# A change to a kernel

A Trainium2 kernel in raw Bass for eight cores. Each change is traced through the code before it is run; then its result is given, and at the end why.

## The kernel

This version passes the check below. Parts that the changes do not touch are left out, as marked.

~~~python
from contextlib import ExitStack
import numpy as np
import concourse.bass as bass
from concourse import mybir
F32 = mybir.dt.float32
F16 = mybir.dt.float16
BF16 = mybir.dt.bfloat16
ALU = mybir.AluOpType
ACT = mybir.ActivationFunctionType
AX = mybir.AxisListType
P = 128
CORES = 8
BY_BATCH = ("x", "ctx_512")
SLOTS = 4
HALF = SLOTS // 2
D = 256
DC = D // P
FF = 1024
FC = FF // P
LAT = 64
H0, HD0 = 16, 16
H1, KV1, HD1 = 32, 8, 8
HX, KX, QX, RX = 16, 128, 192, 64
QH = QX // 2
NKEY = 1444
NCH = 12
KP = -(-NKEY // NCH)
LASTK = NKEY - (KP - 1) * NCH
EPS = 1e-5
MAGIC = 12582912.0
QMAX, QMIN = 32767.0, -32768.0
ACT_SCALE = 0.1
PART1 = 4 * HD1
NEG = -1.0e30
HPB = 4
VROWS = P // HPB
SUM_ROW = HD0
NPIECE = 3
UH = 4
UNITS = HX // UH
PAIRS = NCH // 2
CPIECE = NCH // NPIECE
FRONT = (["xT0", "qk0", "v0", "kv_x0", "out_a0", "ln1", "xT1", "q_x0"]
         + [("x0", r, half) for r in range(H0 // HPB) for half in ("scores", "turn", "values")] + ["x0_pause", ("x0", H0 // HPB, "last")]
         + ["oT1", "out_x0", "ln2", "xT2", "hid_a", "hid_pause", "hid_b", "out_f0", "ln3", "normed", "quant_x",
            "quant_xT", "qkv1", "rope", "low1", "qT1", "kT1", "kT1_pause"]
         + [("a1", r, half) for r in range(H1 // HPB) for half in ("scores", "turn", "values")] + ["a1_pause", ("a1", H1 // HPB, "last")]
         + ["quant_o", "quant_oT", "out_a1"])
LAG = 1
LONG_LAG = 3
GROW = "hid_a"
SHRINK = "quant_xT"
STARTS = [t for t, stage in enumerate(FRONT) if not isinstance(stage, tuple) or stage[2] == "turn" or stage[1:] == (0, "scores")]
GROUPS = [FRONT[lo:hi] for lo, hi in zip(STARTS, STARTS[1:] + [len(FRONT)])]
def group_of(stage):
    return next(g for g, group in enumerate(GROUPS) if stage in group)
def lag_of(g):
    grown = max(0, g - group_of(GROW) + 1)
    shrunk = max(0, g - group_of(SHRINK) + 1)
    return max(LAG, min(LONG_LAG, LAG + grown) - shrunk)
def front_order():
    taken = 0
    for g in range(len(GROUPS)):
        for stage in GROUPS[g]:
            for j in range(HALF):
                yield stage, j
        while taken < g + 1 - lag_of(g):
            for stage in GROUPS[taken]:
                for j in range(HALF, SLOTS):
                    yield stage, j
            taken += 1
LATE = [stage for group in GROUPS[len(GROUPS) - LAG:] for stage in group]
def chunk_keys(c):
    return KP if c < LASTK else KP - 1
def chunk_at(c):
    return c * KP if c < LASTK else LASTK * KP + (c - LASTK) * (KP - 1)
def shape_constants(T):
    ident = np.eye(P, dtype=np.float32)
    causal = np.where(np.tril(np.ones((T, T), bool)), 0.0, NEG).astype(np.float32)
    def heads_of_rows(width):
        return (np.arange(P)[:, None] // width == np.arange(P // width)[None, :]).astype(np.float32)
    def picked(hd):
        picks = np.zeros((P, HPB, hd + 1), np.float32)
        for h in range(HPB):
            for d in range(hd):
                picks[h * VROWS + d, h, d] = 1.0
            picks[h * VROWS + SUM_ROW, h, hd] = 1.0
        return picks
# ... lines 89 to 91 left out
    cos1 = np.tile(np.concatenate([c, c], 1), (1, H1 + KV1)).astype(np.float32)
    sin1 = np.tile(np.concatenate([-s, s], 1), (1, H1 + KV1)).astype(np.float32)
# ... lines 94 to 101 left out
def decoder_kernel(nc, a):
    B, T, _ = a["x"].shape
    assert B == SLOTS and T <= P and HPB * T <= 512
    UQ = UH * T
    HU = UQ // 2
    with ExitStack() as ctx:
        def sb(name, shape, dt=F32):
            return ctx.enter_context(nc.sbuf_tensor(name, shape, dt))
        sems = {}
        def sem(name):
            if name not in sems:
                sems[name] = ctx.enter_context(nc.semaphore(name))
            return sems[name]
        ident = sb("ident_sb", [P, P])
        ident_b = sb("ident_b", [P, P], BF16)
        ident_h = sb("ident_h", [P, P], F16)
        ident_m = sb("ident_m", [P, P], F16)
        ones = sb("ones", [P, P])
        mhalf = sb("mhalf", [P, 1])
        eps = sb("eps", [P, 1])
# ... lines 122 to 142 left out
        NQKV = (H1 + 2 * KV1) * HD1
# ... lines 144 to 149 left out
        def per_slot(name, shape, dt=F32):
            return [sb(f"{name}{j}", shape, dt) for j in range(SLOTS)]
# ... lines 152 to 166 left out
        out_raw = per_slot("out_raw", [T, HPB * (HD0 + 1)])
        score_room = sb("scores", [P, SLOTS, HPB * T])
        scores = [score_room[0:T, j].rearrange("t (h k) -> t h k", h=HPB) for j in range(SLOTS)]
        rowmax = per_slot("rowmax", [T, HPB])
        rowsum = per_slot("rowsum", [T, HPB])
# ... lines 172 to 186 left out
        kblock1 = [b[:].bitcast(F16)[:, :, :, 0:T] for b in kblock]
        normed = attn
        x, y, xTx = xf, attn, xT
        xstat = per_slot("xstat", [T, 16])
# ... lines 191 to 214 left out
        def part(rows, *shape):
            n = int(np.prod(shape))
            at = used[0]
            used[0] += n
            views = [r[0:rows, at:at + n] for r in room]
            if len(shape) == 2:
                views = [w.rearrange("p (a b) -> p a b", a=shape[0]) for w in views]
            return views
# ... lines 223 to 229 left out
        qrkr = part(QH, 2, LAT)
        cqk = part(KX, LAT)
        psum = ctx.enter_context(nc.psum_tensor("psum", [P, 8, 512], F32))
        SCORE = (0, 1)
        ACC = 2
        WORK = (3, 4, 5, 6, 7)
        LATE_BANKS = (5, 6, 7)
        front_bank = [psum[:, b, :] for b in (0, 5, 6, 7)]
        PVC = HPB * T
        def group_keys(j):
            return rot[j][:, H1 * HD1:].rearrange("t (g d) -> t g d", g=KV1).unsqueeze(2)\
                .broadcast_to([T, KV1, H1 // KV1, HD1])
        block = ctx.enter_context(nc.Block())
        table_loads = [(rows0, a["rows0"]), (rows1, a["rows1"]), (picks0, a["picks0"]), (picks1, a["picks1"]), (causal, a["causal"])]
        a0_loads = [(b_a0, a["a0_biases"]), (w_a0_all, a["a0_weights"]), (bo, a["L0_attn_bo"])]
        a1_loads = [(w_qkv, a["L1_attn_w_qkv"].rearrange("(c p) e -> p c e", p=P)),
                    (w_out, a["L1_attn_w_out"].rearrange("(c p) e -> p c e", p=P))]
        x0_loads = [(w_x0kv, a["L0_xattn_Wkv_expand"]),
                    (w_x0q, a["L0_xattn_Wq"].rearrange("(c p) e -> p c e", p=P)),
                    (w_x0o, a["L0_xattn_Wout"].rearrange("(c p) e -> p c e", p=P))]
        f0_loads = [(w_f0a, a["L0_ffn_W1"].rearrange("(c p) e -> p c e", p=P)),
                    (w_f0b, a["L0_ffn_W2"].rearrange("(c p) e -> p c e", p=P))]
        rotary_loads = [(cosx, a["cosx"]), (sinx, a["sinx"]), (cos1, a["cos1"]), (sin1, a["sin1"]),
                        (w_norm, a["L1_attn_w_norm"].to_broadcast([T, D]))]
        late_loads = [(w_f1g[:], a["L1_ffn_w_gate"].rearrange("(c p) e -> p c e", p=P)),
                      (w_f1u, a["L1_ffn_w_up"].rearrange("(c p) e -> p c e", p=P)),
                      (w_f1d[:], a["L1_ffn_w_down"].rearrange("(c p) e -> p c e", p=P))]
        ROTATE_AT = [FRONT[FRONT.index(first) + n] for first in (("x0", H0 // HPB - 1, "turn"), ("a1", 0, "turn"))
                     for n in range(4)]
        ROTATE_STEPS = range(6, 30, 3)
        ROUND_AT = "hid_b"
        PREP_FROM = "ln3"
        PREP_TO = "out_a1"
        PREP_SLOTS = (1, 3)
        prep_points = [(stage, j) for stage, j in front_order() if j in PREP_SLOTS
                       and FRONT.index(PREP_FROM) <= FRONT.index(stage) < FRONT.index(PREP_TO)]
        PREPARE = {prep_points[n * len(prep_points) // (3 * HX)]: n for n in range(3 * HX)}
        assert len(PREPARE) == 3 * HX
        def half_sem(name, j):
            return sem(f"{name}_{'ab'[j // HALF]}")
        def need(eng, name, j, r=0, R=1):
            eng.wait_ge(sem(name), j * R + r + 1)
        step_count = {"vector_step": 0, "pool_step": 0}
        def after_step(eng, name):
            step_count[name] += 1
            eng.wait_ge(sem(name), step_count[name])
        def need_round(eng, name, j, r, R):
            eng.wait_ge(half_sem(name, j), r * HALF + j % HALF + 1)
        EARLY_KEYS = {(("a1", 2 * n, "values"), SLOTS - 1): n for n in range(NPIECE)}
        EARLY_BANKS = (2, 4)
        def early_bank(n):
            return psum[:, EARLY_BANKS[n % len(EARLY_BANKS)], :]
        NORMS = ("ln1", "ln2", "ln3", "ln4")
        XNORMS = ("ln5", "final")
        def need_nth(eng, name, j, tag, tags):
            if tags is XNORMS:
                eng.wait_ge(sem(name), norm_order.index((tag, j, 0)) + 1)
            else:
                eng.wait_ge(half_sem(name, j), tags.index(tag) * HALF + j % HALF + 1)
        def norm_sem(name, j):
            return sem(name) if name.startswith("xnorm") else half_sem(name, j)
        NU = SLOTS * UNITS
        NPAIR = NU * PAIRS
        SUM_OPS = PAIRS
        def added(g):
            U, p = divmod(g, PAIRS)
            return U * SUM_OPS + max(p, 1)
        EARLY_HEADS = HX // 2 // UNITS * (UNITS - 1)
        MAXIMA = UH // 2 * NPIECE
        MAX_AT = (0, 1, 3, 4, MAXIMA, MAXIMA, MAXIMA)
        def maxima_of(U, lo, hi):
            return [("max", U, k) for k in range(lo, hi)]
        FFN = [("gate", 0), ("up", 0), ("gate", 1), ("up", 1)]
        def between(U, p):
            uses = []
            j, u = divmod(U, UNITS)
            if U + 1 < NU:
                uses += [maxima_of(U + 1, k, k + 1) for k in range(MAX_AT[p], MAX_AT[p + 1])]
            if p == 3 and u == 0 and j > 0:
                uses.append([("out", j - 1, 0)])
            if u == 1 and j > 0 and p == 0:
                uses.append([("flip", j - 1, 0)])
            if u == 1 and 0 < j < SLOTS - 1 and 0 < p <= len(FFN):
                uses.append([(FFN[p - 1][0], j - 1, FFN[p - 1][1])])
            if u == 2 and 0 < j < SLOTS - 1 and p == 1:
                uses.append([("down", j - 1, 0)])
            if u == UNITS - 2 and 1 <= p <= NPIECE and j < SLOTS - 1:
                uses.append([("keys", j + 1, p - 1)])
            if p == 0 and u == UNITS - 2 and j + 1 < SLOTS:
                uses.append([("turn", j + 1, 0)])
            return uses
        def unit_items(g):
            U, p = divmod(g, PAIRS)
            j, u = divmod(U, UNITS)
            uses = between(U, p)
            chunks = [("chunk", n, 0) for n in (2 * g + 2, 2 * g + 3) if n < NU * NCH]
            late = [("out_begin", j, 0)] if g == NPAIR - 2 else []
            if g in ROTATE_STEPS:
# ... lines 328 to 330 left out
            if p < PAIRS - 1:
                first, second, rest = uses[0] if uses else [], uses[1] if len(uses) > 1 else [], \
                    [use for group in uses[2:] for use in group]
                items = chunks[:1] + first + chunks[1:] + second + pairs
                items += [("sums", U - 1, 0)] if p == 1 and U >= 1 else []
                items += rest + late
            else:
                items = [("row", U + 1, 0)] if U + 1 < NU else []
                items += [("query", U + 2, 0)] if U + 2 < NU else []
                items += pairs + chunks[:1] + [("context", U, 0)] + chunks[1:] + everything + late
            if j > 0 and (u, p) in NORM_AT and (j < SLOTS - 1 or u == 0):
                items.append((NORM_AT[u, p], j - 1, 0))
            return items
        NORM_AT = {(0, 3): "ln5", (0, 4): "ln5_end", (2, 1): "final", (2, 3): "final_end"}
        def opening():
            late = [("front", j, stage) for stage in LATE for j in range(HALF, SLOTS)]
            ends = [("front_end", j, 0) for j in range(SLOTS)]
            return ends[:1] + [("turn", 0, 0)] + late + [("query", 0, 0)] + ends[1:] \
                + maxima_of(0, 0, MAXIMA) + [("row", 0, 0), ("query", 1, 0)] \
                + [("chunk", 0, 0), ("chunk", 1, 0)]
        def tail():
            i, j = SLOTS - 2, SLOTS - 1
            return [("sums", NU - 1, 0), ("gate", i, 0), ("up", i, 0), ("out", j, 0), ("ln5", j, 0), ("gate", i, 1),
                    ("up", i, 1), ("ln5_end", j, 0), ("flip", j, 0), ("down", i, 0), ("gate", j, 0), ("final", i, 0),
                    ("up", j, 0), ("final_end", i, 0), ("gate", j, 1), ("up", j, 1), ("down", j, 0), ("final", j, 0),
                    ("final_end", j, 0)]
        ITEMS = opening() + [x for g in range(NPAIR) for x in unit_items(g)] + tail()
        norm_order = [item for item in ITEMS if item[0] in XNORMS]
        USES = ("keys", "query", "max", "row", "sums", "out", "flip", "gate", "up", "down", "turn")
        numbers = {x: n for n, x in enumerate(x for x in ITEMS if x[0] in USES and x[:2] != ("turn", 0))}
        BY_ACT = ("row", "turn", "flip")
        act_count = {x: n + 1 for n, x in enumerate(x for x in numbers if x[0] in BY_ACT)}
        dve_count = {x: n + 1 for n, x in enumerate(x for x in numbers if x[0] not in BY_ACT)}
        def released(eng, item):
            if item in act_count:
                eng.wait_ge(sem("act_read"), act_count[item])
            else:
                eng.wait_ge(sem("dve_read"), dve_count[item])
        switch = ITEMS.index(("front_end", SLOTS - 1, 0))
        before, last_in, bank_of, first_use = {}, {}, {}, {}
        held = None
        for at, item in enumerate(ITEMS):
            if item in numbers and item not in bank_of or item[0] == "out_begin":
                free = [b for b in WORK if b != held and (at > switch or b not in LATE_BANKS)]
                banks = [(b, b + 1) for b in free if b + 1 in free] if item[0] == "max" else [(b,) for b in free]
                banks = min(banks, key=lambda both: (max(last_in.get(b, (-1,))[0] for b in both), both))
# ... lines 377 to 383 left out
        def work_bank(item):
            banks = bank_of[item]
            return psum[:, banks[0]:banks[-1] + 1, :] if len(banks) > 1 else psum[:, banks[0], :]
        @block.sync
        def _(sp):
# ... lines 389 to 391 left out
            def load(pairs, name):
                for dst, src in pairs:
                    sp.dma_start(dst[:], src).then_inc(sem(name), 16)
            load(a0_loads, "a0_weights")
            load(table_loads, "tables")
            load(a1_loads, "a1_weights")
            load(x0_loads, "x0_weights")
            def load_head(h):
                i = h % 2
                if h >= 2:
                    sp.wait_ge(sem("head_weights_used"), h - 1)
                for dst, src in ((w128_h[i], a["head_w128"][h]), (w96_h[i], a["head_w96"][h]), (w64_h[i], a["head_w64"][h])):
                    sp.dma_start(dst, src).then_inc(sem(f"head_weights{i}"), 16)
            for h in range(2):
                load_head(h)
            load(f0_loads, "f0_weights")
            load(rotary_loads, "rotary")
            sp.wait_ge(sem("tables_set"), 1)
            full = (KP - 1) * NCH
            for j in range(SLOTS):
                sp.dma_start(ctx_tok[j][0:KP - 1, :, :], a["ctx_512"][j, 0:full, :].rearrange("(p c) d -> p c d", c=NCH))\
                    .then_inc(sem("ctx_in"), 16)
                sp.dma_start(ctx_tok[j][KP - 1:KP, 0:LASTK, :], a["ctx_512"][j, full:NKEY, :]
                             .rearrange("(p c) d -> p c d", c=LASTK)).then_inc(sem("ctx_in"), 16)
            for h in range(2, HX):
                load_head(h)
            for j in (HALF - 1, SLOTS - 1):
                need(sp, "out_f0", j)
            for dst, src in late_loads:
                sp.dma_start(dst, src).then_inc(sem("late_weights"), 16)
            for j in range(SLOTS):
                need(sp, "final", j)
                sp.dma_start(a["out"][j], y[j][:]).then_inc(sem("stored"), 16)
            sp.wait_ge(sem("stored"), 16 * B)
        @block.tensor
        def _(pe):
            def mm(out, lhsT, rhs, start=True, stop=True):
                return nc.tensor.matmul(out, lhsT, rhs, start=start, stop=stop)
            pe.wait_ge(sem("constants_set"), 1)
            pe.wait_ge(sem("x_in"), 48)
            def prepare_head(n):
                h, third = divmod(n, 3)
                i = h % 2
                at = h % 2 * LAT
                if third == 0:
                    pe.wait_ge(sem(f"head_weights{i}"), 16 * 3 * (h // 2 + 1))
                    if h >= 1:
                        pe.wait_ge(sem("head_stored"), h)
                    for c in range(2):
                        last = mm(psum[0:QH, 1, c * LAT:(c + 1) * LAT], qrT_h[i][:, c * QH:(c + 1) * QH], krT_h[i])
                    last.then_inc(sem("qrkr"), 1)
                elif third == 1:
                    mm(psum[at:at + LAT, 3, 0:D], kckv_h[i], woT_h[i])
                    pe.wait_ge(sem("qrkr_sb"), h + 1)
                    for c in range(2):
                        last = mm(psum[0:KX, 1, 2 * LAT:3 * LAT], kcqT_h[i][:, c, :], qrkr[i][:, c, :], c == 0, c == 1)
                    last.then_inc(sem("cqk"), 1)
                else:
                    pe.wait_ge(sem("cqk_sb"), h + 1)
                    for c in range(DC):
                        last = mm(psum[:, 3, D + c * LAT:D + (c + 1) * LAT], wq_h[i][:, c * P:(c + 1) * P], cqk[i])
                    last.then_inc(sem("head_weights_used"), 1)
            def flip(out, src, dtype=F32):
                for c in range(DC):
                    last = nc.tensor.transpose(out[:, c * T:(c + 1) * T], src[:, c * P:(c + 1) * P],
                                               (ident if dtype == F32 else ident_b)[0:T, 0:T])
                return last
            def project(out, lhsT, rhs, chunks):
                for c in range(chunks):
                    last = mm(out, lhsT[:, c, :], rhs[:, c, :], c == 0, c == chunks - 1)
                return last
            def feature_major(out, w, src, cols):
                for n, m in enumerate(cols):
                    for c in range(DC):
                        last = mm(out[:, n * T:(n + 1) * T], w[:, c, m * P:(m + 1) * P], src[:, c, :],
                                  c == 0, c == DC - 1)
                return last
            def attention_round(j, stage):
                tag, r, half = stage
                heads, groups, hd, picks = (H0, H0, HD0, picks0) if tag == "x0" else (H1, KV1, HD1, picks1)
                R = heads // HPB
                bank = front_bank[j]
                if half == "scores":
                    if r == 0:
                        need(pe, "x0_qT" if tag == "x0" else "kT1_sb", j)
# ... lines 477 to 479 left out
                    need_round(pe, tag + "_kblock", j, r, R)
                    mm(bank[0:T, 0:HPB * T], ident_b[0:T, 0:T], mask[:], True, False)
                    if tag == "x0":
                        last = mm(bank[0:T, 0:HPB * T], qT[j][:, r // (P // HD0 // HPB), :],
                                  kblock[j][:, r % 2, :, :], False, True)
                    else:
                        last = mm(bank[0:T, 0:HPB * T], qpartsT[j][:, r, :], kblock1[j][:, r % 2, :, :], False, True)
                    last.then_inc(half_sem(tag + "_scores", j), 1)
                elif half == "values":
# ... lines 489 to 491 left out
                    for h in range(HPB):
                        last = mm(bank[h * VROWS:(h + 1) * VROWS, PVC:PVC + T], vaug[j][:, (r * HPB + h) * groups // heads, :],
                                  probsT[j][:, h, :])
                    last.then_inc(half_sem(tag + "_values", j), 1)
                else:
                    if half == "turn":
                        need_round(pe, tag + "_shifted", j, r, R)
                        for h in range(HPB):
                            last = nc.tensor.transpose(bank[0:T, h * T:(h + 1) * T], scores[j][:, h, :],
                                                       ident[0:T, 0:T])
                    if r > 0:
                        need_round(pe, tag + "_outT", j, r - 1, R)
                        last = mm(bank[0:T, PVC:PVC + HPB * (hd + 1)], outT[j], picks[:].rearrange("p h d -> p (h d)"))
                    last.then_inc(half_sem(tag + "_turned", j), 1)
            def front(j, stage):
# ... lines 507 to 509 left out
                elif stage == "xT0":
                    mm(bank[0:LAT, DC * T:(DC + 1) * T], ctx_head[:, j, :], ident[0:T, 0:T])
                    flip(bank, xf[j]).then_inc(sem("xT0"), 1)
                elif stage == "qk0":
# ... lines 514 to 520 left out
                elif stage == "kv_x0":
                    need(pe, "phi_v", j, 1, 2)
                    pe.wait_ge(sem("x0_weights"), 16 * len(x0_loads))
                    for m in range(DC):
                        mm(bank[:, m * T:(m + 1) * T], w_x0kv[:, m * P:(m + 1) * P], ctx_headT[j][:])
                    mm(bank[0:T, DC * T:DC * T + D], ctx_headT[j][:], w_x0kv[:, D:2 * D]).then_inc(sem("kv_x0"), 1)
                elif stage == "out_a0":
                    need(pe, "context0", j)
                    need(pe, "x0_v", j)
                    mm(bank[0:T, 0:D], ones[0:1, 0:T], bo[0:1, :], True, False)
                    for c in range(DC):
                        last = mm(bank[0:T, 0:D], kv0[j][:, c, :], w_a0["Wo"][:, c, :], False, c == DC - 1)
                    last.then_inc(sem("out_a0"), 1)
                elif stage == "xT1":
# ... lines 535 to 557 left out
                elif stage == "out_f0":
                    need(pe, "gelu", j)
                    project(bank[0:T, 0:D], hid[j], w_f0b, FC).then_inc(sem("out_f0"), 1)
                elif stage == "quant_xT":
                    need(pe, "quant_x", j)
                    flip(bank.bitcast(BF16), quant[j], BF16).then_inc(sem("quant_xT"), 1)
                elif stage == "qkv1":
                    need(pe, "quant_xT_sb", j)
                    project(bank[0:T, 0:NQKV], quantT[j], w_qkv_i, DC).then_inc(sem("qkv1"), 1)
                elif stage in ("qT1", "kT1"):
                    need(pe, "low1", j)
                    if stage == "kT1":
                        need(pe, "qT1_sb", j)
                    src = (qparts if stage == "qT1" else kparts)[j][:].rearrange("t h s d -> t (h s d)")
                    for r in range(H1 // HPB):
                        last = nc.tensor.transpose(bank.bitcast(F16)[:, r * T:(r + 1) * T],
                                                   src[:, r * P:(r + 1) * P], ident_h[0:T, 0:T])
                    last.then_inc(sem(stage), 1)
                elif stage == "quant_oT":
                    need(pe, "quant_o", j)
                    flip(bank.bitcast(BF16), quant[j], BF16).then_inc(sem("quant_oT"), 1)
                elif stage == "out_a1":
                    need(pe, "quant_oT_sb", j)
                    project(bank[0:T, 0:D], quantT[j], w_out_i, DC).then_inc(sem("out_a1"), 1)
            def project_heads(out, j, first, end):
                pe.wait_ge(sem("unit_out"), j * UNITS + end * UNITS // (HX // 2))
                for h in range(first, end):
                    last = mm(out[0:T, 0:D], ctxn[h // UH][:, h % UH * T:(h % UH + 1) * T], out_w[:, h, :],
                              h == 0, h == HX // 2 - 1)
                return last
            def turn_keys(out, j, k):
                for c in range(k * CPIECE, (k + 1) * CPIECE):
                    K, at = chunk_keys(c), chunk_at(c) - chunk_at(k * CPIECE)
                    last = nc.tensor.transpose(out[0:LAT, at:at + K], key[j][0:K, c, :], ident[0:K, 0:K])
                return last
            def early_keys(k):
                need(pe, "keys_rotated", 0)
                if k >= len(EARLY_BANKS):
                    pe.wait_ge(sem("early_low"), k - len(EARLY_BANKS) + 1)
                turn_keys(early_bank(k), 0, k).then_inc(sem("early_keys"), 1)
            def take(item):
                for last in before[item]:
                    released(pe, last)
                if any(b in LATE_BANKS for b in first_use[item]):
                    need(pe, "ln4", SLOTS - 1)
                return work_bank(item)
            def score_chunk(n):
                U, c = divmod(n, NCH)
                j = U // UNITS
                if c == 0:
                    need(pe, "key_ones", j)
                    pe.wait_ge(sem("q_again"), U + 1)
                    released(pe, ("row", U, 0))
                if n >= len(SCORE):
                    pe.wait_ge(sem("chunk_exp"), n - len(SCORE) + 1)
                K, at = chunk_keys(c), chunk_at(c)
                out = psum[0:K, SCORE[n % len(SCORE)], 0:UQ]
                mm(out, keyT_hi[j][:, at:at + K], q_hl[U % 2][:], True, False)
                mm(out, keyT_lo[j][:, at:at + K], q_hm[U % 2][:], False, True).then_inc(sem("chunk_scores"), 1)
            def value_pair(g):
                U, p = divmod(g, PAIRS)
                pe.wait_ge(sem("chunk_exp"), (2 * g + 2))
                if p == 0 and U >= 1:
                    pe.wait_ge(sem("context_copied"), U)
                for s in range(2):
                    c = 2 * p + s
                    K = chunk_keys(c)
                    for half in range(2):
                        last = mm(psum[half * LAT:(half + 1) * LAT, ACC, 0:HU], key[U // UNITS][0:K, c, :],
                                  prob[g % 4][0:K, s, half * HU:(half + 1) * HU], c == 0, c == NCH - 1)
                last.then_inc(sem("pairs_used"), 1)
            def walk(items):
                for item in items:
                    what, i, k = item
                    if item == ("out", SLOTS - 1, 0):
                        out = work_bank(item)
                    elif item in numbers:
                        out = take(item)
                    if what == "front":
                        front(i, k)
                    elif what == "out_begin":
                        project_heads(take(("out", i, 0)), i, 0, EARLY_HEADS)
                    elif what == "chunk":
                        score_chunk(i)
                    elif what == "pair":
                        value_pair(i)
                    elif what == "turn":
                        need(pe, "ln4", i)
                        if i == 0:
                            flip(front_bank[0], x[i]).then_inc(sem("xT4"), 1)
                        else:
                            flip(out, x[i]).then_inc(sem("work_ready"), 1)
                    elif what == "keys":
                        need(pe, "keys_rotated", i)
                        turn_keys(out, i, k).then_inc(sem("work_ready"), 1)
                    elif what == "query":
                        j, u = divmod(i, UNITS)
                        if u < 2 and j == 0:
                            need(pe, "xT4_sb", j)
                        elif u < 2:
                            released(pe, ("turn", j, 0))
                        for pair in range(UH // 2):
                            h = u * UH + 2 * pair
                            for c in range(DC):
                                last = mm(out[:, pair * T:(pair + 1) * T],
                                          score_w[:, c, h:h + 2, :].rearrange("p h l -> p (h l)"),
                                          xTx[j][:, c, :], c == 0, c == DC - 1)
                        last.then_inc(sem("work_ready"), 1)
                    elif what == "max":
                        j = i // UNITS
                        if k == 0:
                            released(pe, ("query", i, 0))
                        heads, piece = k // NPIECE, k % NPIECE
                        lo, hi = chunk_at(piece * CPIECE), chunk_at((piece + 1) * CPIECE)
                        for s in range(2):
                            h = 2 * heads + s
                            last = mm(out[0:T, s, 0:hi - lo], q_hl[i % 2][:, h * T:(h + 1) * T], keyT_hi[j][:, lo:hi])
                        last.then_inc(sem("work_ready"), 1)
                    elif what == "row":
                        pe.wait_ge(sem("umax"), (i + 1))
                        for h in range(UH):
                            last = mm(out[LAT:LAT + 1, h * T:(h + 1) * T], umax[:, h:h + 1], ident_m[0:T, 0:T])
                        last.then_inc(sem("work_ready"), 1)
                    elif what == "sums":
                        if i < NU - 1:
                            pe.wait_ge(sem("prob_sum"), (i + 1) * SUM_OPS)
                            parts = [ptotal]
                        else:
                            pe.wait_ge(sem("prob_sum"), i * SUM_OPS + PAIRS - 2)
                            pe.wait_ge(sem("chunk_exp"), 2 * NPAIR)
                            parts = [psums[:, 0], psums[:, 1], prob[(NPAIR - 1) % 4][:, 0], prob[(NPAIR - 1) % 4][:, 1]]
                        for n, part_of in enumerate(parts):
                            K = KP if n < 2 else chunk_keys(NCH - 1)
                            for half in range(2):
                                last = mm(out[half * LAT:(half + 1) * LAT, 0:HU], ones[0:K, 0:LAT],
                                          part_of[0:K, half * HU:(half + 1) * HU], n == 0, n == len(parts) - 1)
                        last.then_inc(sem("work_ready"), 1)
                    elif what == "out":
                        project_heads(out, i, EARLY_HEADS if i == SLOTS - 1 else 0, HX // 2).then_inc(sem("work_ready"), 1)
                    elif what == "flip":
                        need(pe, "ln5", i)
                        flip(out, y[i]).then_inc(sem("work_ready"), 1)
                    elif what in ("gate", "up"):
                        released(pe, ("flip", i, 0))
                        pe.wait_ge(sem("late_weights"), 16 * len(late_loads))
                        feature_major(out, w_f1g if what == "gate" else w_f1u, xTf, range(k * HPB, (k + 1) * HPB))\
                            .then_inc(sem("work_ready"), 1)
                    elif what == "down":
                        for c in range(FC):
                            if c % HPB == 0:
                                released(pe, ("up", i, c // HPB))
                            last = mm(out[0:T, 0:D], fhid[:, c // HPB, c % HPB * T:(c % HPB + 1) * T], w_f1d[:, c, :],
                                      c == 0, c == FC - 1)
                        last.then_inc(sem("work_ready"), 1)
            for stage, j in front_order():
                if (stage, j) == (ROUND_AT, 0):
                    pe.wait_ge(sem("wabs"), 1)
                    mm(psum[:, 3, 0:2], ones[:], wstat[:, 0:2]).then_inc(sem("wabs_sum"), 1)
                front(j, stage)
                if (stage, j) in PREPARE:
                    prepare_head(PREPARE[stage, j])
                if (stage, j) in EARLY_KEYS:
                    early_keys(EARLY_KEYS[stage, j])
            pe.wait_ge(sem("head_stored"), HX)
            walk(ITEMS)
        @block.scalar
        def _(act):
            def run(out, in_, func=ACT.Copy, **kw):
                return nc.scalar.activation(out, in_, func, **kw)
            def measure_weights():
                act.wait_ge(sem("a1_weights"), 16 * len(a1_loads))
                run(wtmp, w_qkv[:], ACT.Abs, accum_out=wstat[:, 0:1]).then_inc(sem("wabs_qkv"), 1)
                act.wait_ge(sem("wabs_qkv"), 1)
                run(wtmp[:, :, 0:D], w_out[:], ACT.Abs, accum_out=wstat[:, 1:2]).then_inc(sem("wabs"), 1)
            def prepare_head(n):
                h, third = divmod(n, 3)
                i = h % 2
                at = h % 2 * LAT
                if third == 0:
                    act.wait_ge(sem("qrkr"), h + 1)
                    run(qrkr[i].rearrange("p c d -> p (c d)"), psum[0:QH, 1, 0:2 * LAT]).then_inc(sem("qrkr_sb"), 1)
                elif third == 1:
                    act.wait_ge(sem("cqk"), h + 1)
                    run(cqk[i], psum[:, 1, 2 * LAT:3 * LAT]).then_inc(sem("cqk_sb"), 1)
                else:
                    if h == 0:
                        act.wait_ge(sem("wround"), 6)
                    act.wait_ge(sem("head_weights_used"), h + 1)
                    run(out_w[at:at + LAT, h // UH * 2 + h % UH // 2, :], psum[at:at + LAT, 3, 0:D])
                    run(score_w[:, :, h, :], psum[:, 3, D:D + DC * LAT].rearrange("p (c d) -> p c d", c=DC))\
                        .then_inc(sem("head_stored"), 1)
            def two(src):
                return src[:, 0:DC * T].rearrange("p (c t) -> p c t", c=DC)
            def front(j, stage):
                bank = front_bank[j]
                if isinstance(stage, tuple):
                    tag, r, half = stage
                    R, hd = (H0 // HPB, HD0) if tag == "x0" else (H1 // HPB, HD1)
                    if half == "values":
                        need_round(act, tag + "_values", j, r, R)
                        run(outT[j], bank[:, PVC:PVC + T]).then_inc(half_sem(tag + "_outT", j), 1)
                    elif half != "scores":
                        need_round(act, tag + "_turned", j, r, R + 1)
                        if half == "turn":
# ... lines 762 to 790 left out
                elif stage == "hid_b":
                    if j % 2 == 1:
                        for i in (j - 1, j):
                            need(act, "grid", i)
                            run(hid[i][:], hid[i][:], ACT.Gelu_apprx_tanh).then_inc(sem("gelu"), 1)
                elif stage == "normed":
                    need(act, "ln3", j)
                    run(normed[j][:], xf[j][:], ACT.Square, accum_out=stat[j][:, 10:11]).then_inc(sem("squares"), 1)
                elif stage in ("quant_xT", "quant_oT"):
                    need(act, stage, j)
                    run(quantT[j][:], two(bank.bitcast(BF16))).then_inc(sem(stage + "_sb"), 1)
                elif stage == "rope":
                    need(act, "rotated", j)
                    q = rot[j][:, 0:H1 * HD1].rearrange("t (h d) -> t h d", d=HD1)
# ... lines 805 to 808 left out
                    last.then_inc(sem("high1"), 1)
                elif stage == "qT1":
                    need(act, "qT1", j)
                    run(qpartsT[j][:], bank.bitcast(F16)[:, 0:H1 // HPB * T].rearrange("p (r t) -> p r t", t=T))\
                        .then_inc(sem("qT1_sb"), 1)
            def copy_keys(j, k, w):
                lo, hi = chunk_at(k * CPIECE), chunk_at((k + 1) * CPIECE)
                run(keyT_hi[j][0:LAT, lo:hi], w[0:LAT, 0:hi - lo])
                run(keyT_hi[j][LAT:P, lo:hi], w[0:LAT, 0:hi - lo]).then_inc(sem("key_again"), 1)
            def early_keys(k):
                need(act, "a1_v", 0)
                act.wait_ge(sem("early_keys"), k + 1)
                copy_keys(0, k, early_bank(k))
            def exp_chunk(n):
                g, s = divmod(n, 2)
                act.wait_ge(sem("chunk_scores"), (n + 1))
                if g >= 4:
                    act.wait_ge(sem("pairs_used"), (g - 3))
                    act.wait_ge(sem("prob_sum"), added(g - 4))
                K = chunk_keys(n % NCH)
                run(prob[g % 4][0:K, s, :], psum[0:K, SCORE[n % len(SCORE)], 0:UQ], ACT.Exp).then_inc(sem("chunk_exp"), 1)
            def walk(items):
                for item in items:
                    what, i, k = item
                    if what == "front":
                        front(i, k)
                    elif what == "chunk":
                        exp_chunk(i)
                    elif what == "context":
                        act.wait_ge(sem("pairs_used"), (i + 1) * PAIRS)
                        u = i % UNITS
                        run(ctxn[u // 2][:, u % 2 * HU:(u % 2 + 1) * HU], psum[:, ACC, 0:HU]).then_inc(sem("context_copied"), 1)
                    elif item == ("turn", 0, 0):
                        act.wait_ge(sem("xT4"), 1)
                        run(xTx[0][:], two(front_bank[0])).then_inc(sem("xT4_sb"), 1)
                    elif what in ("turn", "keys", "query", "flip", "gate", "row"):
                        act.wait_ge(sem("work_ready"), numbers[item] + 1)
                        w = work_bank(item)
                        if what == "turn":
                            run(xTx[i][:], two(w)).then_inc(sem("act_read"), 1)
                        elif what == "row":
                            run(q_hm[i % 2][LAT:LAT + 1, :], w[LAT:LAT + 1, 0:UQ]).then_inc(sem("act_read"), 1)
                        elif what == "keys":
# ... lines 852 to 871 left out
        def _(dve):
            V = nc.vector
            dve.wait_ge(sem("x_in"), 48)
            dve.wait_ge(sem("tables"), 16 * len(table_loads))
            V.tensor_copy(ident_b[:], ident[:])
            V.tensor_copy(ident_h[:], ident[:])
            V.tensor_scalar(ident_m[:], ident[:], -1.0, None, ALU.mult)
            V.tensor_copy(mask[:], causal[:].unsqueeze(1).broadcast_to([T, HPB, T])).then_inc(sem("tables_made"), 1)
            def round_weights():
                dve.wait_ge(sem("wabs_sum"), 1)
                V.tensor_scalar(wstat[:, 2:3], psum[:, 3, 0:1], 1.0 / (D * NQKV), EPS, ALU.mult, ALU.max)
                V.tensor_scalar(wstat[:, 3:4], psum[:, 3, 1:2], 1.0 / (D * D), EPS, ALU.mult, ALU.max)\
                    .then_inc(sem("wscale"), 1)
                dve.wait_ge(sem("wscale"), 1)
# ... lines 886 to 897 left out
            def variance(j, tag, tags, name, t, st):
                V.bn_stats(st[:, 0:6], t[:]).then_inc(sem("vector_step"), 1)
                after_step(dve, "vector_step")
                V.bn_aggr(st[:, 6:8], st[:, 0:6]).then_inc(norm_sem(name + "_var", j), 1)
            def normalise(j, tag, tags, name, out, t, st):
                need_nth(dve, name + "_rstd", j, tag, tags)
                V.tensor_scalar(out[:], t[:], st[:, 6:7], st[:, 9:10], ALU.subtract, ALU.mult).then_inc(sem(tag), 1)
            def residual(j, ready, tag):
                need(dve, ready, j)
                V.tensor_tensor(xf[j][:], front_bank[j][0:T, 0:D], xf[j][:], ALU.add).then_inc(sem("vector_step"), 1)
                after_step(dve, "vector_step")
                variance(j, tag, NORMS, "norm", xf[j], stat[j])
            def attention_round(j, stage):
                tag, r, half = stage
                heads, hd = (H0, HD0) if tag == "x0" else (H1, HD1)
                R = heads // HPB
                bank = front_bank[j]
                raw = bank[0:T, 0:HPB * T].rearrange("p (h t) -> p h t", h=HPB)
                if half == "scores":
                    need_round(dve, tag + "_scores", j, r, R)
                    V.tensor_reduce(rowmax[j][:], raw, AX.X, ALU.max).then_inc(sem("vector_step"), 1)
                    after_step(dve, "vector_step")
                    V.tensor_tensor(scores[j][:], raw, rowmax[j][:].unsqueeze(2).broadcast_to([T, HPB, T]),
                                    ALU.subtract).then_inc(half_sem(tag + "_shifted", j), 1)
                elif half != "turn" and r > 0:
                    need_round(dve, tag + "_kept", j, r - 1, R)
                    sums = out_raw[j][:, 0:HPB * (hd + 1)].rearrange("p (h d) -> p h d", h=HPB)
# ... lines 925 to 950 left out
            def front(j, stage):
# ... lines 952 to 958 left out
                elif stage == "v0":
# ... lines 960 to 966 left out
                    for c in range(DC):
                        last = V.tensor_tensor_scan(expq[j][:, 0, c, :], ones[:, 0:T], kv0[j][:, c, :], 0.0,
                                                    ALU.mult, ALU.add)
                    last.then_inc(sem("vector_step"), 1)
# ... lines 971 to 978 left out
                elif stage == "out_f0":
                    residual(j, "out_f0", "ln3")
                elif stage in ("ln1", "ln2", "ln3"):
                    normalise(j, stage, NORMS, "norm", xf[j], xf[j], stat[j])
                elif stage in ("hid_a", "hid_b"):
# ... lines 984 to 988 left out
                    if half:
# ... lines 990 to 993 left out
                        V.tensor_scalar(hid[j][:], hid[j][:], MAGIC, ACT_SCALE, ALU.subtract, ALU.mult)\
                            .then_inc(sem("grid"), 1)
                elif stage == "quant_x":
                    need(dve, "rms", j)
                    dve.wait_ge(sem("rotary"), 16 * len(rotary_loads))
                    scaled = V.scalar_tensor_tensor(out=normed[j][:], in0=xf[j][:], scalar=stat[j][:, 13:14],
                                                    in1=w_norm[:], op0=ALU.mult, op1=ALU.mult)
                    if j % HALF == HALF - 1:
                        scaled.then_inc(sem("vector_step"), 1)
                        after_step(dve, "vector_step")
                        quantise((j - 1, j), normed, 6, "quant_x")
                elif stage == "qkv1":
                    need(dve, "qkv1", j)
                    V.tensor_scalar(qkv[j][:], bank[0:T, 0:NQKV], stat[j][:, 11:12], None, ALU.mult)\
                        .then_inc(sem("qkv1_sb"), 1)
                elif stage == "rope":
                    need(dve, "rot_sin", j)
                    n = (H1 + KV1) * HD1
                    V.tensor_tensor(qkv[j][:, 0:n], qkv[j][:, 0:n], cos1[:], ALU.mult).then_inc(sem("vector_step"), 1)
                    after_step(dve, "vector_step")
                    V.tensor_tensor(rot[j][:], rot[j][:], qkv[j][:, 0:n], ALU.add).then_inc(sem("rotated"), 1)
                elif stage == "low1":
                    need(dve, "high1", j)
                    q = rot[j][:, 0:H1 * HD1].rearrange("t (h d) -> t h d", d=HD1)
                    V.tensor_tensor(qparts[j][:, :, 1, :], q, qparts[j][:, :, 0, :], ALU.subtract)
                    V.tensor_tensor(kparts[j][:, :, 2, :].rearrange("t (g r) d -> t g r d", g=KV1), group_keys(j),
                                    kparts[j][:, :, 0, :].rearrange("t (g r) d -> t g r d", g=KV1), ALU.subtract)\
                        .then_inc(sem("low1"), 1)
                elif stage == "kT1":
                    need(dve, "kT1", j)
                    V.tensor_copy(kpartsT[j][:], bank.bitcast(F16)[:, 0:H1 // HPB * T].rearrange("p (r t) -> p r t", t=T))\
                        .then_inc(sem("kT1_sb"), 1)
                elif stage == "quant_o":
                    if j % HALF == HALF - 1:
                        need_round(dve, "a1_attn", j, H1 // HPB - 1, H1 // HPB)
# ... lines 1029 to 1035 left out
            def ones_row(j):
                V.memset(keyT_lo[j][LAT:LAT + 1, :], 1.0).then_inc(sem("key_ones"), 1)
            def lower_keys(j, k, w):
                dve.wait_ge(sem("key_again"), j * NPIECE + k + 1)
                lo, hi = chunk_at(k * CPIECE), chunk_at((k + 1) * CPIECE)
                return V.tensor_tensor(keyT_lo[j][0:LAT, lo:hi], w[0:LAT, 0:hi - lo], keyT_hi[j][0:LAT, lo:hi],
                                       ALU.subtract)
# ... lines 1043 to 1116 left out
        def _(pool):
            G = nc.gpsimd
# ... lines 1119 to 1128 left out
            def root(j, tag, tags, name, st):
                need_nth(pool, name + "_var", j, tag, tags)
                G.tensor_tensor(st[:, 8:9], st[:, 7:8], eps[0:T, :], ALU.add).then_inc(sem("pool_step"), 1)
                after_step(pool, "pool_step")
                G.tensor_tensor(st[:, 9:10], st[:, 8:9], mhalf[0:T, :], ALU.pow).then_inc(norm_sem(name + "_rstd", j), 1)
            def block_keys(j, tag, r):
                heads, rows, blocks, keysT = (H0, rows0, kblock, kT0) if tag == "x0" else (H1, rows1, kblock1, kpartsT)
                per = rows.shape[1] // HPB
                if r >= 2:
                    need_round(pool, tag + "_scores", j, r - 2, heads // HPB)
                at = r % per * HPB
                G.tensor_tensor(blocks[j][:, r % 2, :, :],
                                keysT[j][:, r // per:r // per + 1, :].broadcast_to([P, HPB, T]),
                                rows[:, at:at + HPB].unsqueeze(2).broadcast_to([P, HPB, T]), ALU.mult)\
                    .then_inc(half_sem(tag + "_kblock", j), 1)
            def front(j, stage):
                if isinstance(stage, tuple):
                    tag, r, half = stage
                    if half == "scores" and r + 1 < (H0 if tag == "x0" else H1) // HPB:
                        block_keys(j, tag, r + 1)
                elif stage == "kv_x0":
                    need(pool, "kT0", j)
                    block_keys(j, "x0", 0)
                elif stage in ("out_a0", "out_x0", "out_f0", "out_a1"):
                    tag = {"out_a0": "ln1", "out_x0": "ln2", "out_f0": "ln3", "out_a1": "ln4"}[stage]
                    root(j, tag, NORMS, "norm", stat[j])
                elif stage == "normed":
                    need(pool, "squares", j)
                    G.tensor_tensor(stat[j][:, 12:13], stat[j][:, 10:11], per_d[0:T, :], ALU.mult)\
                        .then_inc(sem("pool_step"), 1)
                    after_step(pool, "pool_step")
                    G.tensor_tensor(stat[j][:, 14:15], stat[j][:, 12:13], eps[0:T, :], ALU.add)\
                        .then_inc(sem("pool_step"), 1)
                    after_step(pool, "pool_step")
                    G.tensor_tensor(stat[j][:, 13:14], stat[j][:, 14:15], mhalf[0:T, :], ALU.pow)\
                        .then_inc(sem("rms"), 1)
                elif stage == "qkv1":
                    need(pool, "qkv1_sb", j)
                    n = (H1 + KV1) * HD1
                    q3 = qkv[j][:, 0:n].rearrange("t (h d) -> t h d", d=HD1)
                    r3 = rot[j][:].rearrange("t (h d) -> t h d", d=HD1)
                    s3 = sin1[:].rearrange("t (h d) -> t h d", d=HD1)
                    half = HD1 // 2
                    G.tensor_tensor(r3[:, :, 0:half], q3[:, :, half:HD1], s3[:, :, 0:half], ALU.mult)
                    G.tensor_tensor(r3[:, :, half:HD1], q3[:, :, 0:half], s3[:, :, half:HD1], ALU.mult)\
                        .then_inc(sem("rot_sin"), 1)
                    G.tensor_copy(vaug[j][:, 0:KV1, 0:HD1], qkv[j][:, n:].rearrange("t (g d) -> t g d", g=KV1))\
                        .then_inc(sem("a1_v"), 1)
                elif stage == "kT1":
                    need(pool, "kT1_sb", j)
                    block_keys(j, "a1", 0)
# ... lines 1180 to 1198 left out
            def add_probabilities(g):
# ... lines 1200 to 1205 left out
                K = chunk_keys(2 * p)
# ... lines 1207 to 1215 left out
            def walk(items):
                for item in items:
                    what, i, k = item
                    if what == "front":
                        front(i, k)
                    elif what == "rotate":
                        rotate_keys(*pieces[k])
                    elif what == "pair":
                        add_probabilities(i)
                    elif what in ("ln5", "final"):
                        root(i, what, XNORMS, "xnorm", xstat[i])
# ... lines 1227 to 1232 left out
def kernel(**inputs):
# ... lines 1234 to 1236 left out
    T = v["x"].shape[1]
# ... lines 1238 to 1255 left out
    for name, arr in v.items():
# ... lines 1257 to 1260 left out
        args[name] = nc.dram_tensor(f"in_{name}", shape, mybir.dt.from_np(arr.dtype), kind="ExternalInput").ap()
    per_core = v["x"].shape[0] // CORES
    args["out"] = nc.dram_tensor("out_x", (per_core,) + v["x"].shape[1:], F32, kind="ExternalOutput").ap()
# ... lines 1264 to 1269 left out
~~~

## The check

Each version is built for the chip and then run in the instruction-level simulator with its race detector on. The run must end, and the outputs must be finite and agree with the reference within bounds. A version can fail by a data race, a semaphore race, a deadlock, NaN or inf, wrong values, a read of memory that it has not written, or a refusal by the build. The simulator fills memory that was never written with NaN and refuses most reads of bytes that still belong to an earlier tile. The race detector takes semaphore waits and drains, with what follows from them, as order. Queue order serves between TensorE's matmuls and transposes, except in the row-tile case below; on another engine it does not order a compute instruction's write after an earlier compute instruction's read, whatever the distance. It also counts as data races, when nothing orders them, two engines on one PSUM bank and 32-partition quadrant, reads included; two matmuls from different row tiles of one tiling mode into one bank and quadrant; and two Pool instructions in which different Q7 cores both read or both write the same 16 partitions, the cores being counted from each operand's start partition. A wait on an engine's compute instruction covers its earlier compute instructions. Most reads of SBUF or PSUM bytes last written under another tensor's name are refused, padding included.

## Change 1, to the kernel above

~~~diff
--- before.py
+++ after.py
@@ -275,6 +275,9 @@
             eng.wait_ge(sem(name), step_count[name])
         def need_round(eng, name, j, r, R):
             eng.wait_ge(half_sem(name, j), r * HALF + j % HALF + 1)
+        FILL = {"ln3": 1, "normed": 2, "quant_x": 3, "quant_xT": 1, "qkv1": 1, "rope": 2, "low1": 2, "qT1": 1, "kT1": 1,
+                "kT1_pause": 3, ("a1", 0, "scores"): 2, ("a1", 1, "scores"): 2, "quant_o": 3, "out_a1": 2}
+        FILL_TURN, FILL_QUERY, FILL_MAX, FILL_ROW, FILL_CHUNK = 4, 4, 2, 4, 4
         EARLY_KEYS = {(("a1", 2 * n, "values"), SLOTS - 1): n for n in range(NPIECE)}
         EARLY_BANKS = (2, 4)
         def early_bank(n):
@@ -429,6 +432,10 @@
                 return nc.tensor.matmul(out, lhsT, rhs, start=start, stop=stop)
             pe.wait_ge(sem("constants_set"), 1)
             pe.wait_ge(sem("x_in"), 48)
+            filler = ones[:].bitcast(BF16)
+            def fill(n):
+                for _ in range(2 * n):
+                    mm(psum[:, 1, 2 * P:4 * P], ident_b[:], filler)
             def prepare_head(n):
                 h, third = divmod(n, 3)
                 i = h % 2
@@ -633,8 +640,13 @@
                         out = work_bank(item)
                     elif item in numbers:
                         out = take(item)
+                    if what == "row" and i == 0:
+                        fill(FILL_ROW)
+                    if what == "chunk" and i == 0:
+                        fill(FILL_CHUNK)
                     if what == "front":
                         front(i, k)
+                        fill(FILL.get(k, 0))
                     elif what == "out_begin":
                         project_heads(take(("out", i, 0)), i, 0, EARLY_HEADS)
                     elif what == "chunk":
@@ -645,6 +657,7 @@
                         need(pe, "ln4", i)
                         if i == 0:
                             flip(front_bank[0], x[i]).then_inc(sem("xT4"), 1)
+                            fill(FILL_TURN)
                         else:
                             flip(out, x[i]).then_inc(sem("work_ready"), 1)
                     elif what == "keys":
@@ -663,6 +676,8 @@
                                           score_w[:, c, h:h + 2, :].rearrange("p h l -> p (h l)"),
                                           xTx[j][:, c, :], c == 0, c == DC - 1)
                         last.then_inc(sem("work_ready"), 1)
+                        if i == 0:
+                            fill(FILL_QUERY)
                     elif what == "max":
                         j = i // UNITS
                         if k == 0:
@@ -673,6 +688,8 @@
                             h = 2 * heads + s
                             last = mm(out[0:T, s, 0:hi - lo], q_hl[i % 2][:, h * T:(h + 1) * T], keyT_hi[j][:, lo:hi])
                         last.then_inc(sem("work_ready"), 1)
+                        if i == 0:
+                            fill(FILL_MAX)
                     elif what == "row":
                         pe.wait_ge(sem("umax"), (i + 1))
                         for h in range(UH):
@@ -714,6 +731,7 @@
                     pe.wait_ge(sem("wabs"), 1)
                     mm(psum[:, 3, 0:2], ones[:], wstat[:, 0:2]).then_inc(sem("wabs_sum"), 1)
                 front(j, stage)
+                fill(FILL.get(stage, 0))
                 if (stage, j) in PREPARE:
                     prepare_head(PREPARE[stage, j])
                 if (stage, j) in EARLY_KEYS:
~~~

### Trace

1. The hunks in order.
   - Hunk 1 adds the dict `FILL` (stage to count) and the five constants `FILL_TURN, FILL_QUERY, FILL_MAX, FILL_ROW, FILL_CHUNK`.
   - Hunk 2 adds `filler = ones[:].bitcast(BF16)` and `fill(n)`, which issues `2 * n` matmuls into `psum[:, 1, 2 * P:4 * P]`: bank 1, columns 256 to 511, all 128 partitions. It has no semaphore.
   - Hunk 3, in the PE `walk`, fills before row 0 and chunk 0 and after each `front` item.
   - Hunks 4 to 6 fill after turn 0, query 0 and each max of unit 0.
   - Hunk 7, in the PE front loop, adds `fill(FILL.get(stage, 0))` after `front(j, stage)` and before `prepare_head`.

2. Operands of `fill`. `ones` is [128, 128] fp32, so the bitcast gives [128, 256] bf16. `ident_b` is [128, 128] bf16. The output is [128, 256] fp32, 1024 bytes, inside one 2 KiB bank. An fp32 1.0 splits into bf16 0 and 1, so every product is finite. No new allocation is made. The matmul is legal.

3. Who writes the operands before the first read? `ones` is covered by `pe.wait_ge(sem("constants_set"), 1)` at the head of the PE block. `ident_b` is copied at the start of the DVE block. Before `ln3`, PE has run an x0 turn, which does `need_round(pe, tag + "_shifted", ...)`, a later DVE instruction. That covers the earlier copy, so both reads are ordered.

4. Does `start=True` in `fill` spoil an accumulation? It clears the written-bits of bank 1 in all four quadrants. The groups in bank 1 are the qrkr matmuls (each complete in itself), the cqk pair `c == 0, c == 1`, and the score chunk's hi and lo pair. Each pair is issued back to back with no fill between, and the columns of qrkr and cqk (0 to 191) lie outside 256 to 511. The values survive.

5. Who else touches bank 1 while the front loop runs? `prepare_head` writes `psum[0:QH, 1, c * LAT:(c + 1) * LAT]` in third 0 and increments `qrkr`. ACT then does `act.wait_ge(sem("qrkr"), h + 1)` and reads `psum[0:QH, 1, 0:2 * LAT]`, incrementing `qrkr_sb`. In third 1, PE waits `qrkr_sb >= h + 1`, writes columns 128 to 191 and increments `cqk`; ACT reads `psum[:, 1, 2 * LAT:3 * LAT]` and increments `cqk_sb`, which PE awaits in third 2. So between thirds there is an ACT read of bank 1 in flight, and PE's wait for it sits at the head of the next third. The question is whether a fill lies between a third and that wait.

6. The order of stages. The groups number `ln3` 22, `normed` 23, `quant_x` 24, `quant_xT` 25, `qkv1` 26. `GROW` is group 18 and `SHRINK` is 25, so `lag_of` is 3 for 19 to 24, 2 at 25 and 1 from 26.
   - g=22: `ln3` for slots 0, 1, then `hid_pause` for 2, 3.
   - g=23: `normed` for 0, 1, then `hid_b` for 2, 3.
   - g=24: `quant_x` for 0, 1, then `out_f0` for 2, 3.
   - g=25: `quant_xT` for 0, 1, then `taken < 24` runs groups 22 and 23: `ln3` for 2, 3 and `normed` for 2, 3.
   - g=26: `qkv1` for 0, 1, then `quant_x` and `quant_xT` for 2, 3.

7. The prepare points. `ln3` up to but not including `out_a1` is 38 stages: 10 up to `kT1_pause`, 24 of a1, then `a1_pause`, the last round, `quant_o` and `quant_oT`. Two slots give 76 points, and step n is at point `n * 76 // 48`: 0, 1, 3, 4, 6, 7, 9. In order, the points are `ln3`/1, `normed`/1, `quant_x`/1, `quant_xT`/1, `ln3`/3, `normed`/3, `qkv1`/1. So step 0 (head 0, third 0) follows `ln3`/1, step 1 follows `normed`/1, step 2 follows `quant_xT`/1 and step 3 (head 1, third 0) follows `ln3`/3.

8. First trip. After `prepare_head(0)` PE goes through `hid_pause` for slots 2 and 3 (no `FILL` entry), then `front(0, "normed")`, then `fill(2)`: four matmuls into bank 1. ACT's read of `psum[0:96, 1, 0:128]` was released by `qrkr` = 1 and may be running. PE waits `qrkr_sb >= 1` only in `prepare_head(1)`, after the fills of both `normed`/0 and `normed`/1. The PE `front` is partly left out (lines 535 to 557), so a wait in `hid_pause` cannot be excluded from print alone; a place without such a gap is needed.

9. A tighter place. At g=25, `prepare_head(3)` follows `ln3`/3 and its last instruction is the qrkr matmul with `qrkr` reaching 2. The next PE work is `front(2, "normed")` and then `fill(2)`. The printed PE branches hold nothing for `normed`; its work stands in ACT (`need(act, "ln3", j)` with the Square) and Pool (`root mean` steps waiting `squares`). Even if an unseen PE branch waited there, it would have to name an event after ACT's qrkr copy of head 1. The printed order that awaits that copy is `qrkr_sb >= 2` in `prepare_head(4)`, which follows `qkv1`/1, four fill stages or more later.

10. Is the overlap a fault although columns differ? The fill writes columns 256 to 511 and ACT reads 0 to 127. The Trainium skill's PSUM page says that two engines on one bank and 32-partition quadrant collide even at disjoint columns, and the check counts that as a data race. ACT reads partitions 0 to 95, quadrants 0 to 2; fill writes all four quadrants. So the pair conflicts and nothing orders it.

11. Could PE queue order help? It orders the fill after the qrkr matmul only. ACT is a different engine, and its read is after that matmul but neither before nor after the fill. The suspicion stands.

12. Further places, briefly. Step 1's cqk read of `psum[:, 1, 128:192]` is followed by `quant_x` fills before step 2's `cqk_sb` wait; intervening `hid_b` and `out_f0` waits may cover that one, and the outcome does not need it. In `walk`, `pe.wait_ge(sem("head_stored"), HX)` precedes everything, and `head_stored` follows ACT's last bank 1 copies; in the order of `ITEMS` the turn, query, max, row and chunk 0 fills all precede chunk 1, the first score use of bank 1. Those close.

13. Row tiles: fill has K = 128 and cqk has K = 96, so both start at row 0; the qrkr operands also pair from their own start. No different row tiles of one mode arise from the printed lines. No semaphore count changes, so neither a hang nor a semaphore race is introduced.

14. Weighing. Legality, initialisation, values and waits hold. The fills between a prepare third and its successor's wait write bank 1 while ACT may read it, first after `normed`/0 and most plainly after `prepare_head(3)`. The forecast is a PSUM bank conflict reported as a data race.

Verdict before the run: it fails with a data race (chance of passing: 4 in 100).

### Result

The version failed with a data race.

~~~text
PsumBankConflict: PSUM bank conflict (core 0): Activation READ(psum) and the earlier PE WRITE(psum) both use PSUM bank 1, partitions 0-31, and nothing orders them: the earlier instruction is PE instruction #387 and engine Activation is only synchronized with PE instructions through #379.
Prior Instruction I-712 :  PE Matmult out=[dt.float32@psum_set+768:[[4096, 128], [1, 256]]] in=[dt.bfloat16@ones_set:[[256, 128], [1, 256]], dt.bfloat16@ident_b_set:[[128, 128], [1, 128]]] start_tensor_calc=True stop_tensor_calc=True tile_size=(128, 128) tile_position=(0, 0) 
Current Instruction I-4176 : ACT Activation wait:S[qrkr]>=1 out=[dt.float32@prob_ring_set+1088:[[3200, 96], [1, 128]]] in=[dt.float32@psum_set+512:[[4096, 96], [1, 128]], 0, 1, 0] func=ActivationFunctionType.Copy  update:S[qrkr_sb]++1
~~~

## Trying a fix

Step 8 found it: Activation I-4176, waiting `qrkr` >= 1, reads bank 1 after PE #379, while fill matmul I-712, PE #387, writes `psum_set+768`, also bank 1. Front-loop fills need another bank; bank 4 serves, with `early_low` awaited after its early keys. Walk fills stay behind `head_stored`.

~~~diff
--- before.py
+++ after.py
@@ -434,7 +434,7 @@
             pe.wait_ge(sem("x_in"), 48)
             filler = ones[:].bitcast(BF16)
-            def fill(n):
+            def fill(n, bank=1):
                 for _ in range(2 * n):
-                    mm(psum[:, 1, 2 * P:4 * P], ident_b[:], filler)
+                    mm(psum[:, bank, 2 * P:4 * P], ident_b[:], filler)
             def prepare_head(n):
                 h, third = divmod(n, 3)
@@ -732,5 +732,7 @@
                     mm(psum[:, 3, 0:2], ones[:], wstat[:, 0:2]).then_inc(sem("wabs_sum"), 1)
                 front(j, stage)
-                fill(FILL.get(stage, 0))
+                if stage == "quant_o":
+                    pe.wait_ge(sem("early_low"), len(EARLY_BANKS))
+                fill(FILL.get(stage, 0), EARLY_BANKS[1])
                 if (stage, j) in PREPARE:
                     prepare_head(PREPARE[stage, j])
~~~

Bank 4 holds only early key piece 1 in the printed front loop. All fills through `("a1", 1, "scores")` precede it, and those from `quant_o` wait for its readers, since `early_low` follows `key_again`. Walk fills in bank 1 precede chunk 1. The risks are an unseen user of bank 4 and a left-out DVE increment that comes too late or is missing; both look unlikely. Chance of passing: 87 in 100.

The patched version passed the check.

The run confirms that moving the front-loop fills to bank 4 removes the race and that `early_low` reaches 2 in time; both rested partly on left-out lines. The patch cures the fault and keeps every fill. The new wait holds PE before the `quant_o` fills of all four slots, where the first would do, and the left-out DVE order may make even that one redundant. No run tested the wait alone, and the patched version was not run on a chip. The words "need another bank" are too strong: a PE wait for the outstanding ACT copy before the fills would order them in bank 1 too, though that was not run.

## Why change 1 failed

Two engines' accesses to one bank and 32-partition quadrant need an order between them, whatever the columns. The check states this rule, and the Trainium skill's PSUM page gives the hardware side.

In the passing kernel PE wrote nothing to bank 1 between the copy and its wait.

By that page a chip is harmed when the two overlap: the run ends with status 1004, and the colliding read mostly returns wrong data, near the edge of the overlap even without the error.

The trace in hindsight. Steps 5, 7 and 8 decided it. The run names head 0, step 8's place. Eight fills, `2 * 2` for each of two slots, fill the gap between the two PE numbers, so the doubt about `hid_pause` is settled: no wait there orders the copy. The message says nothing of step 9's head 1 place.

False, step 5: "sits at the head of the next third"; in third 1 a bank 3 matmul comes before the `qrkr_sb` wait. False, step 12: "intervening `hid_b` and `out_f0` waits may cover that one"; `out_f0` for slots 2 and 3 comes after the `quant_x` fills of slots 0 and 1, so only `hid_b` could.

Step 13's qrkr row start rested on shapes left out.

To carry over. When matmuls without a semaphore are added to keep the TensorEngine busy, list every other engine's access to the same PSUM bank in the 32-partition quadrants that they write, whatever the columns. Check that PE's waits, directly or through other waits, put each earlier access before the filler, and that each later access is ordered in the same way after a PE compute instruction, such as a matmul or transpose, or an explicit PE drain, that follows the filler.
